# A change to a kernel

A Trainium2 kernel in raw Bass. Each change is traced through the code before it is run; then its result is given, and at the end why.

## The inputs

From the reference program:

~~~python
kernel_name = 'mk_prb_d1_jaxref_r4_186c12'
_drawn_inputs = setup_inputs
def setup_inputs(seed: int=0):
    np.random.seed(seed)
    _w = jnp.asarray
    def _L0_attn_setup():
        import jax, jax.numpy as jnp
        import numpy as np
        B, N, DIM, H = (2, 512, 256, 16)
        DH = DIM // H
        SCALE = DH ** (-0.5)
        def _rotary_emb(n, d, dtype):
            inv_freq = 1.0 / 10000.0 ** (jnp.arange(0, d, 2, dtype=jnp.float32) / d)
            freqs = jnp.outer(jnp.arange(n, dtype=jnp.float32), inv_freq)
            return jnp.concatenate([freqs, freqs], axis=-1).astype(dtype)
        def _rotate_half(x):
            x1, x2 = jnp.split(x, 2, axis=-1)
            return jnp.concatenate([-x2, x1], axis=-1)
        def _apply_rotary(freqs, t):
            return t * jnp.cos(freqs) + _rotate_half(t) * jnp.sin(freqs)
        key = jax.random.key(seed)
        ks = jax.random.split(key, 4)
        x = jax.random.normal(ks[0], (B, N, DIM), dtype=jnp.float32)
        Wq = jax.random.normal(ks[1], (DIM, DIM), dtype=jnp.float32) * DIM ** (-0.5)
        Wkv = jax.random.normal(ks[2], (DIM, DIM), dtype=jnp.float32) * DIM ** (-0.5)
        Wout = jax.random.normal(ks[3], (DIM, DIM), dtype=jnp.float32) * DIM ** (-0.5)
        bout = jnp.zeros((DIM,), dtype=jnp.float32)
        return {'x': x, 'Wq': Wq, 'Wkv': Wkv, 'Wout': Wout, 'bout': bout}
    _L0_attn_in = _L0_attn_setup()
    def _L0_ffn_setup():
        import jax, jax.numpy as jnp
        import numpy as np
        DIM = 256
        HIDDEN = 768
        SCALE = 1.0 / 127.0
        def _dequant(w_int, dtype):
            return w_int.astype(dtype) * jnp.asarray(SCALE, dtype)
        key = jax.random.key(seed)
        k_x, k_g, k_u, k_d = jax.random.split(key, 4)
        x = jax.random.normal(k_x, (4, 512, DIM), dtype=jnp.float32)
        w_gate = jax.random.randint(k_g, (HIDDEN, DIM), -127, 128, dtype=jnp.int32)
        w_up = jax.random.randint(k_u, (HIDDEN, DIM), -127, 128, dtype=jnp.int32)
        w_down = jax.random.randint(k_d, (DIM, HIDDEN), -127, 128, dtype=jnp.int32)
        return {'x': x, 'w_gate': w_gate, 'w_up': w_up, 'w_down': w_down}
    _L0_ffn_in = _L0_ffn_setup()
    _d = {'L0_attn_x': _L0_attn_in['x'], 'L0_attn_Wq': _L0_attn_in['Wq'], 'L0_attn_Wkv': _L0_attn_in['Wkv'], 'L0_attn_Wout': _L0_attn_in['Wout'], 'L0_attn_bout': _L0_attn_in['bout'], 'L0_ffn_w_gate': _L0_ffn_in['w_gate'], 'L0_ffn_w_up': _L0_ffn_in['w_up'], 'L0_ffn_w_down': _L0_ffn_in['w_down']}
    _x0 = _d['L0_attn_x']
    _d['L0_attn_x'] = jax.random.normal(jax.random.fold_in(jax.random.key(seed), 1), (4, 1024, 256), dtype=_x0.dtype)
    del _x0
    return _d
def setup_inputs(seed=0):
    import zlib
    import numpy as np
    out = dict(_drawn_inputs(seed))
    spreads = {'L0_attn_bout': (0.0, 0.8)}
    factors = {'L0_attn_Wq': 8.0, 'L0_attn_Wkv': 8.0, 'L0_attn_Wout': 8.0}
    for name, (base, spread) in spreads.items():
        noise = np.random.default_rng([zlib.crc32(name.encode()), seed]).standard_normal(out[name].shape)
        drawn = base * np.exp(spread * noise) if base else spread * noise
        out[name] = jnp.asarray(drawn.astype(out[name].dtype))
    for name, factor in factors.items():
        out[name] = (out[name] * factor).astype(out[name].dtype)
    return out
~~~

## The kernel

This version passes the check below. Parts that the changes do not touch are left out, as marked.

~~~python
from contextlib import ExitStack
import numpy as np
import concourse.bass as bass
from concourse import mybir
ALU = mybir.AluOpType
ACT = mybir.ActivationFunctionType
AX = mybir.AxisListType
F32 = mybir.dt.float32
BF16 = mybir.dt.bfloat16
FP16 = mybir.dt.float16
I32 = mybir.dt.int32
P = 128
BATCH, SEQ, DIM = 4, 1024, 256
HEADS, DH = 16, 16
# ... lines 15 to 18 left out
CHUNK = 512
CT = CHUNK // P
CPB = SEQ // CHUNK
BT = SEQ // P
NCHUNK = BATCH * CPB
KD = DIM // P
KH = HIDDEN // P
HG = HEADS * DH // P
HPG = P // DH
PAIRS = BATCH * HEADS // 2
PPB = HEADS // 2
RING = 4
STEPS = BT
NPART = 3
# ... lines 33 to 40 stand in the diff
    xt = x.rearrange("b (t p) d -> b p t d", p=P)
    out_t = out.rearrange("b (t p) d -> b p t d", p=P)
# ... lines 43 to 50 stand in the diff
        def sem(name):
            return ctx.enter_context(nc.semaphore(name))
        identf = sb("identf", [P, P], F32)
        identb = sb("identb", [P, P], BF16)
        rope_sb = sb("rope_sb", [P, BT, 2, 2, DH], F32)
        wqkv = sb("wqkv", [P, KD, 2 * DIM], F32)
        wo = sb("wo", [P, HG, DIM], F32)
        bias = sb("bias", [P, DIM], F32)
# ... lines 59 to 61 left out
        x_all = sb("x_all", [P, BATCH * BT, DIM], F32)
        v_all = sb("v_all", [P, BATCH * BT, DIM], F32)
        stats = sb("stats", [P, BATCH * BT, 6], F32)
        mv = sb("mv", [P, BATCH * BT, 2], F32)
        std = sb("std", [P, BATCH * BT], F32)
        rstd = sb("rstd", [P, BATCH * BT], F32)
        epsb = sb("epsb", [P, 1], F32)
        arena = sb("arena", [P, 15 * 1024], F32)
        zeros = sb("zeros", [P, MAXES], F32)
        used = [0]
        def carve(words, dt, pattern=None, **dims):
            a = arena[:, used[0]:used[0] + words]
            used[0] += words
            if dt != F32:
                a = a.bitcast(dt)
            return a.rearrange(pattern, **dims) if pattern else a
# ... lines 78 to 87 left out
        used[0] = 0
# ... lines 89 to 92 left out
        used[0] = after_ints + 2 * CT * DIM + KD * CHUNK + 4 * 2 * DIM + CT * 2 * DIM
        parts += [carve(NPART * CHUNK // 2, BF16, "p (s n) -> p s n", s=NPART) for _ in range(2)]
        assert used[0] <= 15 * 1024
        gact = [sb(f"gact{i}", [P, CHUNK], F32) for i in range(2)]
        hid = [sb(f"hid{i}", [P, CHUNK], F32) for i in range(3)]
# ... lines 98 to 102 left out
        mrest = sb("mrest", [P, 2, MAXES], F32)
        mparts = [sb(f"mparts{i}", [P, P], BF16) for i in range(2)]
        mrows = [sb(f"mrows{i}", [NPART * MAXES, P], BF16) for i in range(2)]
        used[0] = 0
# ... lines 107 to 121 stand in the diff
        std_done = sem("std_done")
        rstd_done = sem("rstd_done")
# ... lines 124 to 150 left out
        max_done = sem("max_done")
        msplit = sem("msplit")
        msplit_done = sem("msplit_done")
        mturned = sem("mturned")
        mrows_done = sem("mrows_done")
        m_in = [sem(f"m_in{i}") for i in range(RING)]
        scores_done = sem("scores_done")
        exp_done = sem("exp_done")
        v_staged = sem("v_staged")
# ... lines 160 to 171 stand in the diff
        def bank_gate(j):
            return ps[:, (4 + 2 * j) % 8, :]
        def bank_up(j):
            return ps[:, (5 + 2 * j) % 8, :]
        def bank_x(k):
            return ps[:, k, :]
        def bank_turn(g):
            return ps[:, 2 + g, :]
# ... lines 180 to 186 stand in the diff
                n = 4 * s + j - back
                if n < 0:
                    return None
# ... lines 190 to 195 stand in the diff
                c = b * CPB + s
                for g in range(4):
                    sp.wait_ge(lo_done, 4 * c + g + 1)
                    dst = parts_d[g // HG, :, bass.ds(b, 1), g % HG, :, s * CHUNK:(s + 1) * CHUNK]
                    sp.dma_start(dst.rearrange("s o p n -> p (s o) n"), parts[g]).then_inc(parts_stored[g], 16)
                    if g == 0:
                        sp.dma_start(v_d[bass.ds(b, 1), :, s * CT:(s + 1) * CT, :].rearrange("o p t d -> p (o t) d"),
                                     qk[:, :, DIM:2 * DIM]).then_inc(v_stored, 16)
            def load_pair(p, ring):
                for dst, o, groups in ((qs, 0, ((0, 3, 0), (3, 2, 0), (5, 1, 0))),
                                       (ks, 1, ((0, 3, 0), (3, 2, 1), (5, 1, 2)))):
                    for row, n, part in groups:
                        for k in range(n):
                            which = part if o == 1 else k
                            sp.dma_start(dst[ring][(row + k) * DH:(row + k + 1) * DH, :, :],
                                         parts_rows[o, which, :, bass.ds(2 * p, 2), :]
                                         ).then_inc(stacks_in[ring], 16)
            def load_mrows(p, slot):
                sp.wait_ge(mrows_done, p + 1)
                sp.dma_start(qs[slot % RING][PROD:ROWS, :, :], mrows[slot % 2][:, :]
# ... lines 216 to 245 stand in the diff
                sp.dma_start(v_all[:, b * BT:(b + 1) * BT, :], v_d[b]).then_inc(v_in, 16)
# ... lines 247 to 293 stand in the diff
                pe.wait_ge(xn_ready, c + 1)
# ... lines 295 to 300 stand in the diff
                pe.wait_ge(rest_done, 4 * c)
                for t in range(CT):
                    for k in range(KD):
                        mm = pe.matmul(bank_proj(t), xnT[:, k, t * P:(t + 1) * P], wqkv[:, k, :],
                                       start=(k == 0), stop=(k == KD - 1))
                    mm.then_inc(proj_done, 1)
# ... lines 307 to 333 left out
            def down(c):
                pe.wait_ge(hh_done, KH * (c + 1))
                pe.wait_ge(hl_done, KH * (c + 1))
                for t in range(CT):
                    for n in range(2 * KH):
                        hp = (hh, hl)[n // KH]
                        mm = pe.matmul(bank_down(t), hp[:, n % KH, t * P:(t + 1) * P], wd[:, n % KH, :],
                                       start=(n == 0), stop=(n == 2 * KH - 1))
                    mm.then_inc(down_done, 1)
            def chunk(c, last):
                project(c)
                gate_up(c)
                if not last:
                    pe.wait_ge(hid_done, KH * c + 3)
# ... lines 348 to 362 stand in the diff
                             ).then_inc(mturned, 1)
            def scores(turn, ls, j):
                s = turn * RING * STEPS + ls
# ... lines 366 to 369 left out
                if kt == 0 and j == 0:
                    pe.wait_ge(m_in[ring], 16 * (turn + ls // (RING * STEPS) + 1))
# ... lines 372 to 376 left out
            def values(s, ls, p):
# ... lines 378 to 382 left out
                for j in range(PER_STEP):
                    mm = pe.matmul(ps[32 * j:32 * j + 32, 7, :], vstage[(ls // STEPS) % 2][:, j // QH, kt, :],
                                   probs[PER_STEP * (ls % 2) + j], start=(kt == 0), stop=(kt == STEPS - 1))
                mm.then_inc(pv_done, 1)
            def maxima(turn, m, h):
# ... lines 388 to 393 left out
                if not isinstance(n, int) or n >= 2:
                    pe.wait_ge(max_done, n - 1)
                for half in range(QH):
# ... lines 397 to 403 stand in the diff
                more = not last_turn or m < RING * STEPS
                if ls % STEPS == T_AT and more_pairs(ls, last_turn):
# ... lines 406 to 416 stand in the diff
                if more:
                    maxima(turn, m, 1)
                if not (isinstance(s, int) and s == 0):
                    values(s - 1, ls - 1, turn * RING + (ls - 1) // STEPS)
            def more_pairs(ls, last_turn):
                return not last_turn or ls // STEPS + 1 < RING
            pe.wait_ge(ones_set, RING)
# ... lines 424 to 455 stand in the diff
                for k in range(KD):
# ... lines 457 to 459 left out
            def silu(c, j):
                act.wait_ge(gate_done, KH * c + j + 1)
                act.wait_ge(hid_done, KH * c + max(j - 1, 0))
                act.activation(gact[j % 2][:, :], bank_gate(j), ACT.Silu, scale=DEQUANT).then_inc(silu_done, 1)
            def high(c, j):
                if j == 0:
                    act.wait_ge(down_done, CT * c)
                act.wait_ge(hid_done, KH * c + j + 1)
                act.activation(hh[:, j, :], hid[j % 3][:, :], ACT.Copy).then_inc(hh_done, 1)
            def chunk(c, last):
                for j in range(KH):
                    silu(c, j)
# ... lines 472 to 477 stand in the diff
                    act.wait_ge(turned, 4 * c + g + 1)
                    act.wait_ge(parts_stored[g], 16 * c)
                    act.activation(parts[g][:, 0, :], bank_turn(g), ACT.Copy).then_inc(hi_done, 1)
# ... lines 481 to 495 stand in the diff
                    act.wait_ge(pv_done, s - 1)
                for j in range(PER_STEP):
                    act.wait_ge(scores_done, PER_STEP * s + j + 1)
                    act.activation(probs[PER_STEP * (ls % 2) + j], ps[:, score_bank(ls, j), :], ACT.Exp
                                   ).then_inc(exp_done, 1)
# ... lines 501 to 540 stand in the diff
                    ins = dve.tensor_scalar(xn[:, t, :], x_all[:, bass.ds(n, 1), :].rearrange("p o d -> p (o d)"),
                                            mv[:, bass.ds(n, 1), 0:1].rearrange("p o d -> p (o d)"),
                                            rstd[:, bass.ds(n, 1)],
                                            ALU.subtract, ALU.mult)
                ins.then_inc(xn_ready, 1)
                dve.wait_ge(xn_ready, turn * CPB + first + 1)
                for t in range(CT):
                    n = turn * BT + first * CT + t
                    row = x_all[:, bass.ds(n, 1), :].rearrange("p o d -> p (o d)")
                    dve.tensor_tensor(row, row, bias[:, :], ALU.add).then_inc(biased, 1)
            def rotate(c, s, t):
                dve.wait_ge(proj_done, CT * c + t + 1)
# ... lines 553 to 560 stand in the diff
                dve.tensor_tensor(b[:, :, :, 0:half], src[:, :, :, half:DH], sin[:, :, :, 0:half], ALU.mult)
                dve.tensor_tensor(b[:, :, :, half:DH], src[:, :, :, 0:half], sin[:, :, :, half:DH], ALU.mult
                                  ).then_inc(rope_read, 1)
            def rotated(c, t):
# ... lines 565 to 567 left out
                dve.wait_ge(rope_read, CT * c + t + 1)
# ... lines 569 to 573 left out
            def chunk(turn, s, last):
# ... lines 575 to 583 left out
                for j in range(KH):
                    dve.wait_ge(silu_done, KH * c + j + 1)
                    dve.wait_ge(up_done, KH * c + j + 1)
                    dve.wait_ge(hh_done, KH * c + max(j - 2, 0))
# ... lines 588 to 593 stand in the diff
                    dve.wait_ge(hi_done, 4 * c + g + 1)
# ... lines 595 to 597 left out
                for t in range(CT):
                    dve.wait_ge(down_done, CT * c + t // 2 * 2 + 2)
                    if t == 0:
                        dve.wait_ge(biased, CT * (c + 1))
                    row = x_all[:, bass.ds(turn * BT + s * CT + t, 1), :].rearrange("p o d -> p (o d)")
# ... lines 603 to 606 left out
            dve.wait_ge(ints_in, 48)
# ... lines 608 to 618 stand in the diff
                n = MAXES * p + k
# ... lines 620 to 622 left out
                dve.tensor_reduce(negmax[pl % 2][:, k:k + 1], ps[:, 2 * (k % 2):2 * (k % 2) + 2, :],
                                  AX.XY, ALU.max, negate=True).then_inc(max_done, 1)
            def rows(p, slot, turn):
                dve.wait_ge(mturned, p + 1)
                if not (isinstance(p, int) and p < 2):
# ... lines 628 to 667 stand in the diff
                pool.memset(mparts[i][:, :], 0.0).then_inc(msplit, 1)
# ... lines 669 to 672 left out
            def chunk(c):
                for j in range(KH):
                    pool.wait_ge(hh_done, KH * c + j + 1)
                    pool.tensor_tensor(hl[:, j, :], hid[j % 3][:, :], hh[:, j, :], ALU.subtract).then_inc(hl_done, 1)
                for g in range(4):
# ... lines 678 to 686 stand in the diff
                    ins = pool.tensor_copy(vstage[slot % 2][:, a, :, 0:DH], src)
                ins.then_inc(v_staged, 1)
            def split_max(p, slot):
                pool.wait_ge(max_done, MAXES * (p + 1))
                if not (isinstance(p, int) and p < 2):
                    pool.wait_ge(mturned, p - 1)
                nm, mp = negmax[slot % 2][:, :], mparts[slot % 2]
                mc = [mp[:, k * MAXES:(k + 1) * MAXES] for k in range(NPART)]
                n = 4 * p + 3
                pool.tensor_tensor(mc[0], nm, zeros[:, :], ALU.add).then_inc(msplit, 1)
                pool.wait_ge(msplit, n + 1)
                pool.tensor_tensor(mrest[:, 0, :], nm, mc[0], ALU.subtract).then_inc(msplit, 1)
                pool.wait_ge(msplit, n + 2)
                pool.tensor_tensor(mc[1], mrest[:, 0, :], zeros[:, :], ALU.add).then_inc(msplit, 1)
                pool.wait_ge(msplit, n + 3)
                pool.tensor_tensor(mc[2], mrest[:, 0, :], mc[1], ALU.subtract).then_inc(msplit, 1)
                pool.wait_ge(msplit, n + 4)
                pool.tensor_tensor(mrest[:, 1, :], zeros[:, :], zeros[:, :], ALU.add).then_inc(msplit_done, 1)
            pool.wait_ge(y_done, CT * NCHUNK)
            for g in range(4):
                pool.wait_ge(parts_stored[g], 16 * NCHUNK)
            for i in range(2):
                pool.memset(vstage[i][:, :, :, DH:2 * DH], 1.0).then_inc(ones_set, 1)
                pool.wait_ge(ones_set, RING + i + 1)
# ... lines 711 to 731 stand in the diff
    angle = np.concatenate([angle, angle], axis=-1)
    sign = np.where(np.arange(DH) < DH // 2, -1.0, 1.0).astype(np.float32)
    cos, sin = np.cos(angle), np.sin(angle) * sign
    scale = np.array([DH ** -0.5, 1.0], np.float32)
    both = np.stack([cos, sin], 1)[:, :, None, :] * scale[None, None, :, None]
    both = both.reshape(BT, P, 2, 2, DH).transpose(1, 0, 2, 3, 4)
# ... lines 738 to 764 left out
~~~

## The check

Each version is built for the chip and then run in the instruction-level simulator with its race detector on. The run must end, and the outputs must be finite and agree with the reference within bounds. A version can fail by a data race, a semaphore race, a deadlock, NaN or inf, wrong values, a read of memory that it has not written, or a refusal by the build. The simulator fills memory that was never written with NaN and refuses most reads of bytes that still belong to an earlier tile.

## Change 1, to the kernel above

~~~diff
--- before.py
+++ after.py
@@ -33,8 +33,17 @@
 PROD = 6 * DH
 ROWS = PROD + NPART
 MAXES = 2 * BT
-LEAD = 12
-T_AT = 5
+LEAD = 11
+T_AT = 6
+INV_AT = 3
+TILE_AT = 5
+FIRST_SLOT = 2
+FIRST = FIRST_SLOT * STEPS + 1
+TURNS = PAIRS // RING - 1
+LAG = 10
+TILES_FROM = (LAG - FIRST_SLOT) // RING
+LAST = FIRST_SLOT + TURNS * RING
+CREDIT = 2
 QH = SEQ // CHUNK
 PER_STEP = 2 * QH
 def build(nc, x, w_q, w_kv, w_out, b_out, w_gate, w_up, w_down, rope, ident, out):
@@ -43,8 +52,10 @@
     parts_d = nc.dram_tensor("parts_d", [2, NPART, BATCH, HG, P, SEQ], BF16).ap()
     parts_rows = parts_d.rearrange("o s b g (h d) n -> o s d (b g h) n", d=DH)
     v_d = nc.dram_tensor("v_d", [BATCH, P, BT, DIM], F32).ap()
-    o_d = nc.dram_tensor("o_d", [PAIRS, PER_STEP, 2 * DH, CHUNK], F32).ap()
-    o_rows = o_d.rearrange("p (a q) r n -> p a r q n", a=2)
+    o_d = nc.dram_tensor("o_d", [BATCH, HG, P, SEQ], F32).ap()
+    o_heads = o_d.rearrange("b g (h d) (q n) -> (b g h) d q n", d=DH, q=QH)
+    inv_d = nc.dram_tensor("inv_d", [BATCH * HEADS, SEQ], F32).ap()
+    inv_groups = inv_d.rearrange("(b g h) n -> b g h n", g=HG, h=HPG)
     with ExitStack() as ctx:
         def sb(name, shape, dt):
             return ctx.enter_context(nc.sbuf_tensor(name, shape, dt))
@@ -107,15 +118,23 @@
         probs = [carve(CHUNK, F32) for _ in range(2 * PER_STEP)]
         vstage = [carve(2 * BT * 2 * DH, F32, "p (a k n) -> p a k n", a=2, k=BT) for _ in range(2)]
         osb = [carve(CHUNK, F32) for _ in range(2)]
-        oall = [carve(HG * SEQ, F32, "p (g n) -> p g n", g=HG) for _ in range(2)]
-        lall = [carve(HG * SEQ, F32, "p (g n) -> p g n", g=HG)]
+        sums = [carve(SEQ * 2 // P, F32) for _ in range(2)]
+        invs = [carve(SEQ * 2 // P, F32) for _ in range(2)]
+        otile = [carve(HG * P, F32, "p (g n) -> p g n", g=HG) for _ in range(2)]
+        itile = [carve(HG * P, F32, "p (g n) -> p g n", g=HG) for _ in range(2)]
+        atile = [carve(HG * P, F32, "p (g n) -> p g n", g=HG) for _ in range(2)]
+        res = [carve(DIM, F32) for _ in range(2)]
         assert used[0] <= 15 * 1024
-        res = [gact[0][:, 0:DIM], gact[1][:, 0:DIM], hid[0][:, 0:DIM], hid[1][:, 0:DIM]]
+        used[0] = 0
+        olast = [carve(HG * CHUNK, F32, "p (g n) -> p g n", g=HG) for _ in range(2)]
+        ilast = [carve(HG * CHUNK, F32, "p (g n) -> p g n", g=HG) for _ in range(2)]
+        rlast = carve(BT * DIM, F32, "p (t d) -> p t d", t=BT)
+        assert used[0] <= 15 * 1024
         ps = ctx.enter_context(nc.psum_tensor("ps", [P, 8, CHUNK], F32))
         consts_in = sem("consts_in")
         wqkv_in = sem("wqkv_in")
         ints_in = sem("ints_in")
-        x_in = [sem(f"x_in{b}") for b in range(BATCH)]
+        x_in = [sem(f"x_in{c}") for c in range(NCHUNK)]
         weights_ready = sem("weights_ready")
         stats_done = sem("stats_done")
         var_done = sem("var_done")
@@ -160,12 +179,17 @@
         pv_done = sem("pv_done")
         o_copied = sem("o_copied")
         o_stored = [sem(f"o_stored{i}") for i in range(2)]
-        o_in = [sem(f"o_in{i}") for i in range(2)]
-        l_in = sem("l_in")
-        attn_ready = sem("attn_ready")
+        inv_done = sem("inv_done")
+        inv_stored = [sem(f"inv_stored{i}") for i in range(2)]
+        tile_in = [sem(f"tile_in{i}") for i in range(2)]
+        divided = sem("divided")
         wout_done = sem("wout_done")
         res_done = sem("res_done")
-        res_stored = [sem(f"res_stored{i}") for i in range(4)]
+        res_free = [sem(f"res_free{i}") for i in range(2)]
+        last_in = [sem(f"last_in{i}") for i in range(2)]
+        last_divided = sem("last_divided")
+        last_res = sem("last_res")
+        last_stored = sem("last_stored")
         block = ctx.enter_context(nc.Block())
         def bank_proj(t):
             return ps[:, t, :]
@@ -180,7 +204,7 @@
         def bank_down(t):
             return ps[:, 6 + t // 2, (t % 2) * DIM:(t % 2 + 1) * DIM]
         def score_bank(s, j):
-            return 4 + (4 * ((s - 1) % (RING * STEPS)) + j) % 3
+            return 4 + (4 * ((s - FIRST) % (RING * STEPS)) + j) % 3
         def bank_user_before(s, j):
             back = 1
             while True:
@@ -190,6 +214,12 @@
                 if score_bank(n // 4, n % 4) == score_bank(s, j):
                     return back
                 back += 1
+        def late_tile(ls):
+            at = (TILE_AT, TILE_AT + 2)
+            if ls % STEPS not in at:
+                return None
+            n = LAST - LAG + 2 * (ls // STEPS - FIRST_SLOT) + at.index(ls % STEPS)
+            return n, n % 2
         @block.sync
         def _(sp):
             def store_chunk(b, s):
@@ -216,30 +246,52 @@
                              ).then_inc(m_in[slot % RING], 16)
             def store_o(p, slot):
                 sp.wait_ge(o_copied, p + 1)
-                sp.dma_start(o_d[bass.ds(p, 1), :, :, :].rearrange("o j r n -> (o j r) n"),
-                             osb[slot % 2]).then_inc(o_stored[slot % 2], 16)
-            for b in range(BATCH):
-                sp.dma_start(x_all[:, b * BT:(b + 1) * BT, :], xt[b]).then_inc(x_in[b], 16)
-                if b == 0:
+                if not isinstance(p, int) or p >= 2:
+                    sp.wait_ge(inv_done, p - 1)
+                sp.dma_start(sums[slot % 2], osb[slot % 2][DH:DH + 32 * (PER_STEP - 1) + 1:32, :]
+                             ).then_inc(o_stored[slot % 2], 16)
+                for q in range(PER_STEP):
+                    sp.dma_start(o_heads[bass.ds(2 * p + q // QH, 1), :, q % QH, :].rearrange("o d n -> (o d) n"),
+                                 osb[slot % 2][32 * q:32 * q + DH, :]).then_inc(o_stored[slot % 2], 16)
+            def store_inv(p, slot):
+                sp.wait_ge(inv_done, p + 1)
+                sp.dma_start(inv_d[bass.ds(2 * p, 2), :], invs[slot % 2]).then_inc(inv_stored[slot % 2], 16)
+            def load_tile(b, t, k):
+                tok = bass.ds(t * P, P)
+                sp.dma_start(otile[k], o_d[bass.ds(b, 1), :, :, tok].rearrange("o g p n -> p (o g) n")
+                             ).then_inc(tile_in[k], 16)
+                for g in range(HG):
+                    src = inv_groups[bass.ds(b, 1), g, :, tok].rearrange("o h n -> (o h) n")
+                    sp.dma_start(itile[k][:, g, :], src.unsqueeze(1).to_broadcast((HPG, DH, P))
+                                 ).then_inc(tile_in[k], 16)
+            def store_res(b, t, n, k):
+                sp.wait_ge(res_done, n + 1)
+                sp.dma_start(out_t[bass.ds(b, 1), :, bass.ds(t, 1), :].rearrange("o p t d -> p (o t d)"),
+                             res[k]).then_inc(res_free[k], 16)
+            for c in range(NCHUNK):
+                sp.dma_start(x_all[:, c * CT:(c + 1) * CT, :],
+                             xt[c // CPB][:, c % CPB * CT:(c % CPB + 1) * CT, :]).then_inc(x_in[c], 16)
+                if c == 1:
                     sp.dma_start(identf[:, :], ident).then_inc(consts_in, 16)
+                    sp.dma_start(bias[:, :], b_out.rearrange("(o n) -> o n", o=1).to_broadcast((P, DIM))
+                                 ).then_inc(consts_in, 16)
                     sp.dma_start(wqkv[:, :, 0:DIM], w_q.rearrange("(k p) n -> p k n", p=P)).then_inc(wqkv_in, 16)
                     sp.dma_start(wqkv[:, :, DIM:], w_kv.rearrange("(k p) n -> p k n", p=P)).then_inc(wqkv_in, 16)
                     sp.dma_start(rope_sb[:, :, :, :, :], rope).then_inc(consts_in, 16)
-                    sp.dma_start(bias[:, :], b_out.rearrange("(o n) -> o n", o=1).to_broadcast((P, DIM))
-                                 ).then_inc(consts_in, 16)
                     sp.dma_start(int_g, w_gate.rearrange("(k p) n -> p k n", p=P)).then_inc(ints_in, 16)
                     sp.dma_start(int_u, w_up.rearrange("(k p) n -> p k n", p=P)).then_inc(ints_in, 16)
                     sp.dma_start(int_d, w_down.rearrange("(k p) n -> p k n", p=P)).then_inc(ints_in, 16)
-            sp.dma_start(wo[:, :, :], w_out.rearrange("(g p) n -> p g n", p=P)).then_inc(consts_in, 16)
-            with sp.Fori(0, BATCH - 1) as b:
-                for s in range(CPB):
-                    store_chunk(b, s)
+            for g in range(HG):
+                sp.dma_start(wo[:, g, :], w_out[g * P:(g + 1) * P, :]).then_inc(res_free[g], 16)
+            store_chunk(0, 0)
+            with sp.Fori(0, BATCH - 1) as i:
+                store_chunk(i, 1)
+                store_chunk(i + 1, 0)
             for g in range(4):
                 sp.wait_ge(parts_stored[g], 16 * CPB)
-            for p in range(RING - 1):
+            for p in range(2):
                 load_pair(p, p)
-            for s in range(CPB):
-                store_chunk(BATCH - 1, s)
+            store_chunk(BATCH - 1, 1)
             sp.wait_ge(v_stored, 16 * NCHUNK)
             sp.wait_ge(y_done, CT * NCHUNK)
             for b in range(BATCH):
@@ -247,47 +299,51 @@
             for g in range(4):
                 sp.wait_ge(parts_stored[g], 16 * NCHUNK)
             load_mrows(0, 0)
-            def slot(p, j, load, rows):
+            def slot(p, j, load, rows, tiles):
                 if load:
-                    sp.wait_ge(scores_done, PER_STEP * STEPS * p)
-                    load_pair(p + RING - 1, (j + RING - 1) % RING)
+                    if not isinstance(p, int) or p >= 2:
+                        sp.wait_ge(scores_done, PER_STEP * STEPS * (p - 1))
+                    load_pair(p + 2, (j + 2) % RING)
+                if not isinstance(p, int) or p >= 1:
+                    store_inv(p - 1, j - 1)
+                if tiles:
+                    sp.wait_ge(divided, CREDIT + tiles[-1][2] - 1)
+                for b, t, n, k in tiles:
+                    load_tile(b, t, k)
+                for b, t, n, k in tiles:
+                    store_res(b, t, n, k)
                 if rows:
                     load_mrows(p + 1, j + 1)
                 store_o(p, j)
-            with sp.Fori(0, PAIRS // RING - 1) as i:
+            for p in range(FIRST_SLOT):
+                slot(p, p, True, True, [])
+            with sp.Fori(0, TILES_FROM) as i:
+                for j in range(FIRST_SLOT, FIRST_SLOT + RING):
+                    slot(i * RING + j, j, True, True, [])
+            with sp.Fori(0, TURNS - TILES_FROM) as i:
                 for j in range(RING):
-                    slot(i * RING + j, j, True, True)
-            for j in range(RING):
-                p = PAIRS - RING + j
-                slot(p, j, p + RING - 1 < PAIRS, p + 1 < PAIRS)
-            for i in range(2):
-                sp.wait_ge(o_stored[i], 16 * PAIRS // 2)
-            def load_sums(b, k):
-                for dst, row, s in ((oall[k], 0, o_in[k]), (lall[0], DH, l_in)):
-                    for g in range(HG):
-                        for pp in range(PPB // HG):
-                            for a in range(2):
-                                at = pp * 2 * DH + a * DH
-                                src = o_rows[bass.ds(b * PPB + g * (PPB // HG) + pp, 1), a, row:row + DH, :, :]
-                                sp.dma_start(dst[at:at + DH, g, :].rearrange("d (q n) -> d q n", q=QH),
-                                             src.rearrange("o d q n -> (o d) q n")).then_inc(s, 16)
-            def store_res(b, k):
-                for t in range(BT):
-                    n = k * BT + t
-                    sp.wait_ge(res_done, b * BT + t + 1)
-                    sp.dma_start(out_t[bass.ds(b, 1), :, t, :].rearrange("o p d -> p (o d)"),
-                                 res[n % 4]).then_inc(res_stored[n % 4], 16)
-            for b in range(BATCH):
-                if b >= 1:
-                    sp.wait_ge(attn_ready, b)
-                if b >= 2:
-                    sp.wait_ge(wout_done, BT * (b - 1))
-                load_sums(b, b % 2)
-                if b >= 1:
-                    store_res(b - 1, (b - 1) % 2)
-            store_res(BATCH - 1, (BATCH - 1) % 2)
-            for i in range(4):
-                sp.wait_ge(res_stored[i], 16 * BATCH * BT // 4)
+                    tile = (i // 2, i % 2 * RING + j, i * RING + j, j % 2)
+                    slot(i * RING + LAG + j, LAG + j, True, True, [tile])
+            for j in range(LAST, PAIRS):
+                n = LAST - LAG + 2 * (j - LAST)
+                slot(j, j, False, j + 1 < PAIRS, [(m // BT, m % BT, m, m % 2) for m in (n, n + 1)])
+            store_inv(PAIRS - 1, PAIRS - 1)
+            for k in range(2):
+                sp.wait_ge(inv_stored[k], 16 * PAIRS // 2)
+            for k in range(CPB):
+                tok = slice(k * CHUNK, (k + 1) * CHUNK)
+                sp.dma_start(olast[k], o_d[BATCH - 1, :, :, tok].rearrange("g p n -> p g n")).then_inc(last_in[k], 16)
+                for g in range(HG):
+                    src = inv_groups[BATCH - 1, g, :, tok]
+                    sp.dma_start(ilast[k][:, g, :], src.unsqueeze(1).to_broadcast((HPG, DH, CHUNK))
+                                 ).then_inc(last_in[k], 16)
+            for k in range(4):
+                two = slice(2 * k, 2 * k + 2)
+                sp.wait_ge(last_res, 2 * k + 2)
+                sp.dma_start(out_t[BATCH - 1][:, two, :], rlast[:, two, :]).then_inc(last_stored, 16)
+            sp.wait_ge(last_stored, 16 * 4)
+            for k in range(2):
+                sp.wait_ge(res_free[k], 16 * (1 + (BATCH - 1) * BT // 2))
         @block.tensor
         def _(pe):
             def turn_x(c):
@@ -295,6 +351,8 @@
                 for k in range(KD):
                     for t in range(CT):
                         mm = pe.transpose(bank_x(k)[:, t * P:(t + 1) * P], xn[:, t, k * P:(k + 1) * P], identf[:, :])
+                        if isinstance(c, int) and c + k + t == 0:
+                            mm.then_inc(wout_done, CREDIT)
                     mm.then_inc(xT_ready, 1)
             def project(c):
                 pe.wait_ge(xT_copied, 2 * KD * (c + 1))
@@ -348,15 +406,15 @@
                     turn_x(c + 1)
                 turn_qk(c)
                 down(c)
-            pe.wait_ge(consts_in, 64)
+            pe.wait_ge(consts_in, 48)
             turn_x(0)
             pe.wait_ge(wqkv_in, 32)
             pe.wait_ge(weights_ready, 4)
-            with pe.Fori(0, BATCH - 1) as b:
-                for s in range(CPB):
-                    chunk(b * CPB + s, False)
-            for s in range(CPB):
-                chunk((BATCH - 1) * CPB + s, s == CPB - 1)
+            chunk(0, False)
+            with pe.Fori(0, BATCH - 1) as i:
+                for s in (1, 2):
+                    chunk(i * CPB + s, False)
+            chunk(NCHUNK - 1, True)
             def turn_max(p, slot_of):
                 pe.wait_ge(msplit_done, p + 1)
                 pe.transpose(ps[:, 0, 0:P // 2].bitcast(BF16), mparts[slot_of % 2][:, :], identb[:, :]
@@ -397,7 +455,12 @@
                     mm = pe.matmul(ps[:, 2 * (k % 2) + half, :], qs[ring][0:PROD, a, i * P:(i + 1) * P],
                                    ks[ring][0:PROD, a, half * CHUNK:(half + 1) * CHUNK], start=True, stop=True)
                 mm.then_inc(max_scores, 1)
-            def step(turn, ls, last_turn=False):
+            def project_tile(n, k):
+                pe.wait_ge(divided, CREDIT + n + 1)
+                for g in range(HG):
+                    mm = pe.matmul(ps[:, 0, 0:DIM], atile[k][:, g, :], wo[:, g, :], start=(g == 0), stop=(g == HG - 1))
+                mm.then_inc(wout_done, 1)
+            def step(turn, ls, last_turn=False, tile=None):
                 s = turn * RING * STEPS + ls
                 p = turn * RING + ls // STEPS
                 m = ls + LEAD
@@ -406,11 +469,17 @@
                     even = min(2 * m - 1, MAXES * RING) if last_turn else 2 * m - 1
                     pe.wait_ge(max_done, MAXES * turn * RING + even)
                     turn_max(p + 1, ls // STEPS + 1)
+                if tile:
+                    even = min(2 * m - 1, MAXES * RING) if last_turn else 2 * m - 1
+                    pe.wait_ge(max_done, MAXES * turn * RING + even)
+                    project_tile(*tile)
                 scores(turn, ls, 0)
                 scores(turn, ls, 1)
                 if more:
                     if ls % STEPS == T_AT and more_pairs(ls, last_turn):
                         pe.wait_ge(mrows_done, p + 2)
+                    if tile:
+                        pe.wait_ge(res_done, tile[0] + 1)
                     maxima(turn, m, 0)
                 scores(turn, ls, 2)
                 scores(turn, ls, 3)
@@ -424,32 +493,32 @@
             pe.wait_ge(y_done, CT * NCHUNK)
             pe.wait_ge(rest_done, 4 * NCHUNK)
             for m in range(LEAD):
-                if m == LEAD - 3:
+                if m == T_AT + LEAD - STEPS:
                     pe.wait_ge(max_done, 2 * m - 1)
                     turn_max(0, 0)
                     pe.wait_ge(mrows_done, 1)
                 for h in range(2):
                     maxima(0, m, h)
-            step(0, 0)
-            with pe.Fori(0, PAIRS // RING - 1) as i:
-                for ls in range(1, RING * STEPS + 1):
+            for ls in range(FIRST):
+                step(0, ls)
+            with pe.Fori(0, TILES_FROM) as i:
+                for ls in range(FIRST, FIRST + RING * STEPS):
                     step(i, ls)
-            for ls in range(1, RING * STEPS):
-                step(PAIRS // RING - 1, ls, True)
+            with pe.Fori(0, TURNS - TILES_FROM) as i:
+                for ls in range(FIRST, FIRST + RING * STEPS):
+                    j = ls // STEPS - FIRST_SLOT
+                    step(i + TILES_FROM, ls, tile=(i * RING + j, j % 2) if ls % STEPS == TILE_AT else None)
+            for ls in range(FIRST, RING * STEPS):
+                step(TURNS, ls, True, late_tile(ls))
             values(PAIRS * STEPS - 1, RING * STEPS - 1, PAIRS - 1)
-            for b in range(BATCH):
-                pe.wait_ge(attn_ready, b + 1)
-                if b == 0:
-                    pe.wait_ge(exp_done, PER_STEP * PAIRS * STEPS)
-                    pe.wait_ge(o_copied, PAIRS)
-                for t in range(BT):
-                    n = b * BT + t
-                    if n >= 8:
-                        pe.wait_ge(res_done, n - 7)
-                    for g in range(HG):
-                        mm = pe.matmul(ps[:, n % 8, 0:DIM], oall[b % 2][:, g, t * P:(t + 1) * P], wo[:, g, :],
-                                       start=(g == 0), stop=(g == HG - 1))
-                    mm.then_inc(wout_done, 1)
+            pe.wait_ge(exp_done, PER_STEP * PAIRS * STEPS)
+            pe.wait_ge(o_copied, PAIRS)
+            for t in range(BT):
+                pe.wait_ge(last_divided, t // CT + 1)
+                for g in range(HG):
+                    mm = pe.matmul(ps[:, t, 0:DIM], olast[t // CT][:, g, t % CT * P:(t % CT + 1) * P], wo[:, g, :],
+                                   start=(g == 0), stop=(g == HG - 1))
+                mm.then_inc(wout_done, 1)
         @block.scalar
         def _(act):
             def copy_x(c):
@@ -472,6 +541,8 @@
                     if j >= 1:
                         high(c, j - 1)
                 high(c, KH - 1)
+                if isinstance(c, int) and c == 0:
+                    roots(BT, BATCH * BT)
                 if not last:
                     copy_x(c + 1)
                 for g in range(4):
@@ -481,15 +552,17 @@
                 for g in range(4):
                     act.wait_ge(rest_done, 4 * c + g + 1)
                     act.activation(parts[g][:, 1, :], rest[g], ACT.Copy).then_inc(mid_done, 1)
-            act.wait_ge(var_done, BATCH * BT + 1)
-            act.activation(std[:, :], mv[:, :, 1], ACT.Sqrt, bias=epsb[:, 0:1]).then_inc(std_done, 1)
+            def roots(a, b):
+                act.wait_ge(var_done, b + 1)
+                act.activation(std[:, a:b], mv[:, a:b, 1], ACT.Sqrt, bias=epsb[:, 0:1]).then_inc(std_done, 1)
+            roots(0, BT)
             act.wait_ge(weights_ready, 4)
             copy_x(0)
-            with act.Fori(0, BATCH - 1) as b:
-                for s in range(CPB):
-                    chunk(b * CPB + s, False)
-            for s in range(CPB):
-                chunk((BATCH - 1) * CPB + s, s == CPB - 1)
+            chunk(0, False)
+            with act.Fori(0, BATCH - 1) as i:
+                for s in (1, 2):
+                    chunk(i * CPB + s, False)
+            chunk(NCHUNK - 1, True)
             def exps(turn, ls):
                 s = turn * RING * STEPS + ls
                 if not (isinstance(s, int) and s <= 1):
@@ -501,40 +574,42 @@
             def copy_o(p, slot, turn):
                 act.wait_ge(pv_done, STEPS * (p + 1))
                 if not (isinstance(p, int) and p < 2):
-                    act.wait_ge(o_stored[slot % 2], 16 * (turn * (RING // 2) + slot // 2))
+                    act.wait_ge(o_stored[slot % 2], 16 * (PER_STEP + 1) * (turn * (RING // 2) + slot // 2))
                 act.activation(osb[slot % 2], ps[:, 7, :], ACT.Copy).then_inc(o_copied, 1)
             act.wait_ge(y_done, CT * NCHUNK)
             for g in range(4):
                 act.wait_ge(parts_stored[g], 16 * NCHUNK)
-            exps(0, 0)
-            with act.Fori(0, PAIRS // RING - 1) as i:
-                for ls in range(1, RING * STEPS + 1):
-                    exps(i, ls)
-                    if ls % STEPS == 0:
-                        copy_o(i * RING + ls // STEPS - 1, ls // STEPS - 1, i)
-            t = PAIRS // RING - 1
-            for ls in range(1, RING * STEPS):
-                exps(t, ls)
-                if ls % STEPS == 0:
-                    copy_o(t * RING + ls // STEPS - 1, ls // STEPS - 1, t)
-            copy_o(PAIRS - 1, RING - 1, t)
+            def steps(turn, first, end):
+                for ls in range(first, end):
+                    exps(turn, ls)
+                    if ls % STEPS == 0 and ls:
+                        q = ls // STEPS - 1
+                        copy_o(turn * RING + q, q, turn)
+            steps(0, 0, FIRST)
+            with act.Fori(0, TURNS) as i:
+                steps(i, FIRST, FIRST + RING * STEPS)
+            steps(TURNS, FIRST, RING * STEPS)
+            copy_o(PAIRS - 1, RING - 1, TURNS)
         @block.vector
         def _(dve):
             dve.memset(epsb[:, :], EPS).then_inc(var_done, 1)
-            for b in range(BATCH):
-                dve.wait_ge(x_in[b], 16)
-                for t in range(BT):
-                    n = b * BT + t
-                    dve.bn_stats(stats[:, n, :], x_all[:, n, :]).then_inc(stats_done, 1)
-                    if t >= 1:
-                        dve.wait_ge(stats_done, n)
-                        dve.bn_aggr(mv[:, n - 1, :], stats[:, n - 1, :]).then_inc(var_done, 1)
-                dve.wait_ge(stats_done, n + 1)
-                dve.bn_aggr(mv[:, n, :], stats[:, n, :]).then_inc(var_done, 1)
-            dve.wait_ge(std_done, 1)
-            dve.reciprocal(rstd[:, :], std[:, :]).then_inc(rstd_done, 1)
-            dve.wait_ge(rstd_done, 1)
-            dve.wait_ge(consts_in, 64)
+            def moments(first, n):
+                for t in range(first, first + n):
+                    if t % CT == 0:
+                        dve.wait_ge(x_in[t // CT], 16)
+                    dve.bn_stats(stats[:, t, :], x_all[:, t, :]).then_inc(stats_done, 1)
+                    if t > first:
+                        dve.wait_ge(stats_done, t)
+                        dve.bn_aggr(mv[:, t - 1, :], stats[:, t - 1, :]).then_inc(var_done, 1)
+                dve.wait_ge(stats_done, t + 1)
+                dve.bn_aggr(mv[:, t, :], stats[:, t, :]).then_inc(var_done, 1)
+            def inverse(k, a, b):
+                dve.wait_ge(std_done, k + 1)
+                dve.reciprocal(rstd[:, a:b], std[:, a:b]).then_inc(rstd_done, 1)
+                dve.wait_ge(rstd_done, k + 1)
+            moments(0, BT)
+            inverse(0, 0, BT)
+            dve.wait_ge(consts_in, 48)
             def normalise(turn, first):
                 for t in range(CT):
                     n = turn * BT + first * CT + t
@@ -553,8 +628,8 @@
                 src = bank_proj(t).rearrange("p (o h d) -> p o h d", o=2, d=DH)
                 a = rope_a[t % 2].rearrange("p (o h d) -> p o h d", o=2, d=DH)
                 b = rope_b[t % 2].rearrange("p (o h d) -> p o h d", o=2, d=DH)
-                cos = rope_sb[:, s * CT + t, 0, :, :].unsqueeze(2).to_broadcast((P, 2, HEADS, DH))
-                sin = rope_sb[:, s * CT + t, 1, :, :].unsqueeze(2).to_broadcast((P, 2, HEADS, DH))
+                cos = rope_sb[:, s % CPB * CT + t, 0, :, :].unsqueeze(2).to_broadcast((P, 2, HEADS, DH))
+                sin = rope_sb[:, s % CPB * CT + t, 1, :, :].unsqueeze(2).to_broadcast((P, 2, HEADS, DH))
                 half = DH // 2
                 dve.wait_ge(rope_done, CT * c + max(t - 1, 0))
                 dve.tensor_tensor(a, src, cos, ALU.mult)
@@ -588,6 +663,10 @@
                     dve.wait_ge(hl_done, KH * c + max(j - 2, 0))
                     dve.scalar_tensor_tensor(hid[j % 3][:, :], bank_up(j), DEQUANT * H_SCALE, gact[j % 2][:, :],
                                              ALU.mult, ALU.mult).then_inc(hid_done, 1)
+                    if isinstance(c, int) and c == 0:
+                        moments(BT + 4 * j, 4)
+                if isinstance(c, int) and c == 0:
+                    inverse(1, BT, BATCH * BT)
                 if not last:
                     low_x(c + 1)
                 for g in range(4):
@@ -608,11 +687,11 @@
             for w, i in ((wg, int_g), (wu, int_u), (wd, int_d)):
                 dve.tensor_copy(w[:, :, :], i).then_inc(weights_ready, 1)
             low_x(0)
-            with dve.Fori(0, BATCH - 1) as b:
-                for s in range(CPB):
-                    chunk(b, s, False)
-            for s in range(CPB):
-                chunk(BATCH - 1, s, s == CPB - 1)
+            chunk(0, 0, False)
+            with dve.Fori(0, BATCH - 1) as i:
+                for s in (1, 2):
+                    chunk(i, s, False)
+            chunk(BATCH - 1, 1, True)
             def maxima(turn, m, h):
                 pl, k = m // STEPS, 2 * (m % STEPS) + h
                 p = turn * RING + pl
@@ -628,40 +707,58 @@
                     dve.wait_ge(m_in[(slot - 2) % RING], 16 * (turn + (slot - 2) // RING + 1))
                 n = NPART * MAXES
                 dve.tensor_copy(mrows[slot % 2][:, :], ps[0:n, 0, 0:P // 2].bitcast(BF16)).then_inc(mrows_done, 1)
-            def step(turn, ls, last_turn=False):
+            def invert(p, slot):
+                dve.wait_ge(o_stored[slot % 2], 16 * (PER_STEP + 1) * pairs_before(p, slot))
+                if not isinstance(p, int) or p >= 2:
+                    dve.wait_ge(inv_stored[slot % 2], 16 * (pairs_before(p, slot) - 1))
+                dve.reciprocal(invs[slot % 2], sums[slot % 2]).then_inc(inv_done, 1)
+            def pairs_before(p, slot):
+                return (p - slot % 2) // 2 + 1
+            def add_tile(n, k, row):
+                dve.wait_ge(wout_done, CREDIT + n + 1)
+                dve.wait_ge(res_free[k], 16 * ((n - k) // 2 + 1))
+                dve.tensor_tensor(res[k], ps[:, 0, 0:DIM], x_all[:, bass.ds(row, 1), :].rearrange("p o d -> p (o d)"),
+                                  ALU.add).then_inc(res_done, 1)
+            def step(turn, ls, last_turn=False, tile=None):
                 m = ls + LEAD
-                if ls % STEPS == T_AT and (not last_turn or ls // STEPS + 1 < RING):
-                    rows(turn * RING + ls // STEPS + 1, ls // STEPS + 1, turn)
+                q = ls // STEPS
+                if ls % STEPS == T_AT and (not last_turn or q + 1 < RING):
+                    rows(turn * RING + q + 1, q + 1, turn)
+                if tile:
+                    add_tile(*tile, tile[0])
                 if not last_turn or m < RING * STEPS:
                     maxima(turn, m, 0)
                     maxima(turn, m, 1)
+                if ls % STEPS == INV_AT and (q or not isinstance(turn, int)):
+                    invert(turn * RING + q - 1, q - 1)
             for m in range(LEAD):
-                if m == LEAD - 3:
+                if m == T_AT + LEAD - STEPS:
                     rows(0, 0, 0)
                 maxima(0, m, 0)
                 maxima(0, m, 1)
-            step(0, 0)
-            with dve.Fori(0, PAIRS // RING - 1) as i:
-                for ls in range(1, RING * STEPS + 1):
+            for ls in range(FIRST):
+                step(0, ls)
+            with dve.Fori(0, TILES_FROM) as i:
+                for ls in range(FIRST, FIRST + RING * STEPS):
                     step(i, ls)
-            for ls in range(1, RING * STEPS):
-                step(PAIRS // RING - 1, ls, True)
-            def normalise_sums(b):
-                dve.wait_ge(l_in, 16 * 16 * (b + 1))
-                dve.reciprocal(lall[0], lall[0]).then_inc(rstd_done, 1)
-                dve.wait_ge(o_in[b % 2], 16 * 16 * (b // 2 + 1))
-                dve.wait_ge(rstd_done, b + 2)
-                dve.tensor_tensor(oall[b % 2], oall[b % 2], lall[0], ALU.mult).then_inc(attn_ready, 1)
-            for b in range(BATCH):
-                normalise_sums(b)
-                for t in range(BT):
-                    n = b * BT + t
-                    dve.wait_ge(wout_done, n + 1)
-                    if n >= 4:
-                        dve.wait_ge(res_stored[n % 4], 16 * (n // 4))
-                    dve.tensor_tensor(res[n % 4], ps[:, n % 8, 0:DIM], x_all[:, n, :], ALU.add).then_inc(res_done, 1)
+            with dve.Fori(0, TURNS - TILES_FROM) as i:
+                for ls in range(FIRST, FIRST + RING * STEPS):
+                    j = ls // STEPS - FIRST_SLOT
+                    step(i + TILES_FROM, ls, tile=(i * RING + j, j % 2) if ls % STEPS == TILE_AT else None)
+            for ls in range(FIRST, RING * STEPS):
+                step(TURNS, ls, True, late_tile(ls))
+            invert(PAIRS - 1, PAIRS - 1)
+            for k in range(CPB):
+                dve.wait_ge(last_in[k], 16 * (1 + HG))
+                dve.tensor_tensor(olast[k], olast[k], ilast[k], ALU.mult).then_inc(last_divided, 1)
+            for t in range(BT):
+                dve.wait_ge(wout_done, CREDIT + (BATCH - 1) * BT + t + 1)
+                dve.tensor_tensor(rlast[:, t, :], ps[:, t, 0:DIM], x_all[:, (BATCH - 1) * BT + t, :], ALU.add
+                                  ).then_inc(last_res, 1)
         @block.gpsimd
         def _(pool):
+            pool.memset(mrest[:, 1, :], 0.0).then_inc(divided, CREDIT)
+            pool.wait_ge(divided, CREDIT)
             pool.memset(zeros[:, :], 0.0).then_inc(msplit, 1)
             for i in range(2):
                 pool.wait_ge(msplit, i + 1)
@@ -678,9 +775,8 @@
                     pool.wait_ge(mid_done, 4 * c + g + 1)
                     pool.tensor_tensor(parts[g][:, 2, :], rest[g], parts[g][:, 1, :], ALU.subtract
                                        ).then_inc(lo_done, 1)
-            with pool.Fori(0, BATCH) as b:
-                for s in range(CPB):
-                    chunk(b * CPB + s)
+            with pool.Fori(0, NCHUNK) as c:
+                chunk(c)
             def stage_values(p, batch, slot, pair):
                 for a in range(2):
                     src = v_all[:, bass.ds(batch * BT, BT), bass.ds(pair * 2 * DH + a * DH, DH)]
@@ -711,21 +807,31 @@
             split_max(0, 0)
             pool.wait_ge(v_in, 16 * BATCH)
             stage_values(0, 0, 0, 0)
-            def slot(turn, j):
-                p = turn * RING + j + 1
-                split_max(p, j + 1)
+            def divide(n, k):
+                pool.wait_ge(tile_in[k], 16 * (1 + HG) * ((n - k) // 2 + 1))
+                pool.wait_ge(wout_done, CREDIT + n - 1)
+                pool.tensor_tensor(atile[k], otile[k], itile[k], ALU.mult).then_inc(divided, 1)
+            def slot(turn, j, tiles):
+                for tile in tiles:
+                    divide(*tile)
+                q = j + 1
+                p = turn * RING + q
+                if isinstance(p, int) and p >= PAIRS:
+                    return
+                split_max(p, q)
                 pool.wait_ge(pv_done, STEPS * (p - 1))
-                q = j + 1
-                stage_values(p, p_batch(turn, q), q, p_pair(turn, q))
-            def p_batch(turn, q):
-                return (turn * RING + q) // PPB
-            def p_pair(turn, q):
-                return (turn * RING + q) % PPB
-            with pool.Fori(0, PAIRS // RING - 1) as i:
+                stage_values(p, p // PPB, q, p % PPB)
+            for j in range(FIRST_SLOT):
+                slot(0, j, [])
+            with pool.Fori(0, TILES_FROM) as i:
+                for j in range(FIRST_SLOT, FIRST_SLOT + RING):
+                    slot(i, j, [])
+            with pool.Fori(0, TURNS - TILES_FROM) as i:
                 for j in range(RING):
-                    slot(i, j)
-            for j in range(RING - 1):
-                slot(PAIRS // RING - 1, j)
+                    slot(i + TILES_FROM, FIRST_SLOT + j, [(i * RING + j, j % 2)])
+            for j in range(FIRST_SLOT, RING):
+                n = LAST - LAG + 2 * (j - FIRST_SLOT)
+                slot(TURNS, j, [(n, n % 2), (n + 1, (n + 1) % 2)])
 def rotary_tables():
     inv = np.float32(1.0) / np.power(10000.0, np.arange(0, DH, 2) / DH).astype(np.float32)
     angle = np.outer(np.arange(SEQ, dtype=np.float32), inv).astype(np.float32)
~~~

### Trace

1. The diff in order.
   - Constants: `LEAD` 11, `T_AT` 6, plus `LAG`, `LAST`, `CREDIT` and the turn counts.
   - `o_d` is re-laid per head, and `inv_d` is new.
   - The arena gains sums, invs, otile, itile, atile and res. An overlay holds olast, ilast and rlast.
   - `x_in` is per chunk. New semaphores are inv_done, inv_stored, tile_in, divided, res_free and the last_* family.
   - `late_tile(ls)` is new.
   - SP interleaves tile loads and result stores with the pairs, and `wo` now signals `res_free[g]`.
   - PE gains `project_tile` into PSUM bank 0, and its loops are peeled at `FIRST`.
   - ACT splits the root and `copy_o` counts 5 DMAs per pair.
   - DVE splits the moments and adds `invert` and `add_tile`.
   - Pool adds `divide`.

2. Constants by hand. PAIRS = 32, RING = 4, STEPS = 8, so FIRST = 17, TURNS = 7, TILES_FROM = 2 and LAST = 30. Loop tiles are n = 4i+j for i 0..4, which gives 0..19. Late tiles: ls 21, 23, 29 and 31 give 20, 21, 22 and 23. That makes 24 tiles, three batches of 8; the fourth batch goes through olast. The counts agree.

3. Arena overlay. `used[0] = 0` directly precedes `probs`, so probs take words 0..4095, vstage 4096..5119 and osb 5120..6143. olast and ilast cover the probs; rlast covers vstage and osb. Could olast be loaded under a live read? SP first waits for every `inv_stored`, which follows `invert`, which waits on `o_stored`, which follows `o_copied` and `pv_done`. That chain closes it. The new tiles are smaller than the removed oall and lall.

4. sums and inv layout. `osb[...][16:113:32]` is rows 16, 48, 80 and 112, so 4×512 = 2048 words into 128×16. Flat order is (a, q, n), and `inv_d[2p:2p+2]` takes the same 2048 words. The order matches.

5. Does `load_tile` at pair 10 read landed o_d and inv_d of pairs 0..7? SP's `store_inv(9)` waits `inv_done >= 10`. `invert(9)` on DVE waits `inv_stored[1]` for pair 7, `invert(8)` waits `inv_stored[0]` for pair 6, and both wait on `o_stored`. Batch 0 is complete, so LAG = 10 is sufficient.

6. Credits. `divided` starts at 2 from Pool's memset, `wout_done` at 2 from the first transpose, and `res_free[k]` at 16 from `wo`. add_tile(0) waits res_free[0] >= 16 and add_tile(2) waits 32, which is store 0. Each increment is ordered before the next, so no semaphore race appears.

7. Who orders PE's first read of `wo`? PE formerly waited `consts_in` 64; now it waits 48 and `wo` is on `res_free`. Only DVE (after the matmul) and SP (at the end) wait on `res_free`. A surviving link is that the later tile_in DMAs run on the same queue. The Trainium skill's DMA page says a semaphore increment is a strongly ordered write landing after earlier writes of that SDMA engine; both transfers have 128 as the slowest dimension, so both use 16 engines. Whether the race detector credits this is not shown, so the spot stays open.

8. Tile in a middle trip: n = 0 at turn 2, ls = 21, m = 32. PE waits max_done up to the preceding even maximum (2m−1), then `project_tile` writes bank 0. In the loop `last_turn` is False, so `more` is True, and `pe.wait_ge(res_done, tile[0] + 1)` runs before `maxima(turn, m, 0)` rewrites banks 0 and 1. DVE's read is protected.

9. Progress around that tile. Pair 10 step 3 runs invert(9). SP then issues store_inv(9) and loads tile 0; Pool divides; PE projects at step 5 and DVE adds; SP's store_res(0) returns; then load_mrows(11) follows `rows` at step 6. Pair 11's maxima end at step 4 (4+11 = 15), so split_max(11) can run. No cycle appears.

10. Last turn, turn = 7, `last_turn=True`. At ls = 21, m = 32 and `more = not last_turn or m < RING * STEPS` is 32 < 32, False. `late_tile(21)` gives (20, 0). `project_tile(20, 0)` writes `ps[:, 0, 0:DIM]`, bank 0. The `res_done` wait is inside `if more:`, so it is skipped here.

11. Who writes bank 0 next? At ls = 22, T_AT = 6 matches and `more_pairs` is 22//8+1 = 3 < 4, so `turn_max(31, 3)` transposes into `ps[:, 0, 0:P // 2]`. Its waits are max_done at 448+min(65, 64) = 512 and msplit_done >= 32. max_done 512 comes from DVE's ls = 20, before `add_tile(20)`. msplit_done 32 comes from split_max(31), which waits max_done 512 and mturned. Does anything else force DVE past `add_tile(20)`?

12. Testing other links. Pool's preceding divide(21) waits `wout_done >= 22`, which is tile 19's projection. SP's store_res(20) waits res_done 21, but SP issued both tile loads before it, so Pool is not held. PE's own scores and values between the two points: `m_in` is waited only at kt == 0, that is at ls 16 and 24; the printed waits otherwise follow ACT. Some lines of `scores` and `values` are left out, but before the change `res_done` rose only after the pair steps, and those lines are unchanged. Nothing printed orders DVE's read of bank 0 for tile 20 before the transpose.

13. The same gap recurs. At ls = 23 `project_tile(21)` writes bank 0 while DVE's `rows(31)` may still read it: the `mrows_done` wait is also inside `if more:`, and project_tile's `divided` chain does not include `rows`. At ls = 31 `project_tile(23)` follows add_tile(22) with divided alone, and tile 23 was loaded before store_res(22). By contrast tile 22 is safe, since its load follows store_res(21).

14. The PSUM page of the Trainium skill says a TensorE write and a VectorE read of one bank and quadrant at once is a collision. Here the conflict also destroys the first 64 columns of tile 20's result if PE gets ahead.

15. Remaining places. Chunk 0's moments cover tiles 8..31 (6×4), with roots waiting 33 and inverse(1) waiting std_done 2. `s % CPB` maps s = 2 to rope half 0. Both hold.

16. Weighing. The structural fault is bank 0 on the last turn: PE rewrites it without waiting for DVE, at ls 22, 23 and 31. Step 7 is a second candidate of the same kind. Deadlock and space look clear. The forecast is that the race detector reports an unordered PE write against a DVE read of PSUM bank 0.

Verdict before the run: it fails with a data race (chance of passing: 7 in 100).

### Result

The version failed with a data race.

~~~text
PsumBankConflict: PSUM bank conflict (core 0): PE WRITE(ps) and the earlier DVE READ(ps) both use PSUM bank 0, partitions 0-31, and nothing orders them: the earlier instruction is DVE instruction #985 and engine PE is only synchronized with DVE instructions through #984.
Prior Instruction I-7769 : DVE TensorTensor wait:S[res_free0]>=176 out=[dt.float32@arena_set+7744:[[15360, 128], [1, 256]]] in=[dt.float32@ps_set:[[4096, 128], [1, 256]], dt.float32@x_all_set+5120:[[8192, 128], [1, 256]]] op=AluOpType.add  update:S[res_done]++1
Current Instruction I-4581 :  PE Matmult wait:S[msplit_done]>=32 out=[dt.bfloat16@ps_set:[[8192, 128], [1, 128]]] in=[dt.bfloat16@identb_set:[[128, 128], [1, 128]], dt.bfloat16@mparts1_set:[[128, 128], [1, 128]]] start_tensor_calc=True stop_tensor_calc=True is_transpose=True tile_size=(128, 128) tile_position=(0, 0)  update:S[mturned]++1
~~~

## Trying a fix

Steps 10 and 11 found it. `res_free0` >= 176 is 16·(20//2+1), `add_tile(20)` at `ls` 21; the PE transpose with `msplit_done` >= 32 is `turn_max(31, 3)` at `ls` 22. The `mrows_done` gap of step 13 is mended by the same move out of `if more:`.

~~~diff
--- before.py
+++ after.py
@@ -476,9 +476,9 @@
                 scores(turn, ls, 0)
                 scores(turn, ls, 1)
+                if ls % STEPS == T_AT and more_pairs(ls, last_turn):
+                    pe.wait_ge(mrows_done, p + 2)
+                if tile:
+                    pe.wait_ge(res_done, tile[0] + 1)
                 if more:
-                    if ls % STEPS == T_AT and more_pairs(ls, last_turn):
-                        pe.wait_ge(mrows_done, p + 2)
-                    if tile:
-                        pe.wait_ge(res_done, tile[0] + 1)
                     maxima(turn, m, 0)
                 scores(turn, ls, 2)
~~~

PE now waits for `add_tile` at `ls` 21, 23, 29 and 31 and for `rows(31)` at `ls` 22, so each bank 0 write follows the DVE access. Steps with `more` true keep their order. The DVE waits there need only stores 18 to 21 and earlier loads, so no cycle appears. No count or space changes. The remaining risk is a fault in the final batch, which the run had not reached. Chance of passing: 86 in 100.

The patched version passed the check.

The pass confirms that the bank-0 conflict of the failing run is gone and that no further fault shows in the check; the patched version was not run on a chip. The patch cures the fault; the `mrows_done` part was not tested alone. Against "need only stores 18 to 21 and earlier loads", `add_tile` also waits for `wout_done` and `rows` for `mturned`; PE posts both earlier.

## Why change 1 failed

The Trainium skill's PSUM page gives the rule: TensorE writing while VectorE reads one bank and quadrant raises an error and can return wrong data. A run on a chip could therefore end that way if the two overlap (not run). Before the change no projection used bank 0 during the pair steps. The projections came after them, behind `attn_ready`, and reused a bank only after `res_done` reached n - 7.

The trace in hindsight. Steps 10 to 12 decided it: the skipped `res_done` wait, then no other chain to `add_tile(20)`.

Step 7 is false in "both transfers have 128 as the slowest dimension": that fits `wo` and `otile`, but the `itile` loads on tile_in have a source that leads with HPG = 8.

Its open doubt, the first read of `wo`, stays unchanged in the patched version, which passed. That settles it for the checker only.

Step 13's further conflicts, `project_tile(21)` after `rows(31)` and `project_tile(23)` after `add_tile(22)`, were not reported by a run of their own. The patched version has neither: PE waits for mrows_done 32 at ls = 22 and for res_done 23 at ls = 29. Step 12 left some lines of `scores` and `values` unseen; the message bears out its conclusion.

To carry over. When a new user of a shared PSUM bank gets its release wait inside a conditional written for another user, run the last turn by hand with that condition false. Then check what still orders the next writer of the bank after the new reader.
